# Convolutional feature extractor followed by two attention and expert layers

A Trainium2 kernel in raw Bass, and a series of changes to it. Each change is traced through the code, then its result is given.

The convolution part streams 51200 slots in 25 steps of 2048: SyncE loads windows, TensorE convolves and transposes, ScalarE applies Gelu, VectorE normalises, and Pool raises variances to the power -0.5. Each fp32 activation of act[0] to act[5] is used as a bf16 high part and an fp16 remainder, and column 0 of act[1] and low[1] carries the last column of one step into the next. The second part runs attention and experts: SyncE refills the two halves of gu_raw and d_raw, ScalarE and VectorE split them into high and low weights, and TensorE accumulates in eight PSUM banks. Every order between engines comes from counted semaphores such as halo1, down and d_split, with increments attached to compute instructions and DMAs.

## The inputs

The reference program's inputs, by name, type and shape:

~~~text
x: float32 [64, 4000]
L0_tok_conv_w0: float32 [128, 1, 10]
L0_tok_ln_g0: float32 [128]
L0_tok_ln_b0: float32 [128]
L0_tok_conv_w1: float32 [128, 128, 3]
L0_tok_ln_g1: float32 [128]
L0_tok_ln_b1: float32 [128]
L0_tok_conv_w2: float32 [128, 128, 3]
L0_tok_ln_g2: float32 [128]
L0_tok_ln_b2: float32 [128]
L0_tok_conv_w3: float32 [128, 128, 3]
L0_tok_ln_g3: float32 [128]
L0_tok_ln_b3: float32 [128]
L0_tok_conv_w4: float32 [128, 128, 3]
L0_tok_ln_g4: float32 [128]
L0_tok_ln_b4: float32 [128]
L0_tok_conv_w5: float32 [128, 128, 2]
L0_tok_ln_g5: float32 [128]
L0_tok_ln_b5: float32 [128]
L0_tok_conv_w6: float32 [128, 128, 2]
L0_tok_ln_g6: float32 [128]
L0_tok_ln_b6: float32 [128]
L0_tok_fln_g: float32 [128]
L0_tok_fln_b: float32 [128]
L0_tok_proj_w: float32 [128, 192]
L0_tok_proj_b: float32 [192]
L0_attn_Wqkv: float32 [192, 576]
L0_attn_bqkv: float32 [576]
L0_attn_Wb1: float32 [192, 128]
L0_attn_Wb2: float32 [128, 60]
L0_attn_temperature: float32 [1]
L0_attn_Wproj: float32 [192, 192]
L0_attn_bproj: float32 [192]
L0_attn_ln_w: float32 [192]
L0_attn_ln_b: float32 [192]
L0_attn_mn_w: float32 [16]
L0_attn_mn_b: float32 [16]
L0_ffn_gate_w: float32 [8, 192]
L0_ffn_shared_gate: float32 [2, 768, 192]
L0_ffn_shared_up: float32 [2, 768, 192]
L0_ffn_shared_down: float32 [2, 192, 768]
L0_ffn_routed_gate: float32 [8, 768, 192]
L0_ffn_routed_up: float32 [8, 768, 192]
L0_ffn_routed_down: float32 [8, 192, 768]
L1_attn_w_qkv: float32 [192, 576]
L1_attn_b_qkv: float32 [576]
L1_attn_w_proj: float32 [192, 192]
L1_attn_b_proj: float32 [192]
L1_ffn_moe0_W1: float32 [192, 768]
L1_ffn_moe0_b1: float32 [768]
L1_ffn_moe0_W2: float32 [768, 192]
L1_ffn_moe0_b2: float32 [192]
L1_ffn_A1_W: float32 [5, 192, 768]
L1_ffn_A1_b: float32 [5, 768]
L1_ffn_A2_W: float32 [5, 768, 192]
L1_ffn_A2_b: float32 [5, 192]
L1_ffn_G_W: float32 [6, 192, 2]
L1_ffn_mids: int32 [64]
~~~

## The kernel

This version passes the check below. Parts that the changes do not touch are left out, as marked.

~~~python
from contextlib import ExitStack
import numpy as np
import concourse.bass as bass
from concourse import mybir
F32 = mybir.dt.float32
F16 = mybir.dt.float16
BF16 = mybir.dt.bfloat16
U32 = mybir.dt.uint32
ALU = mybir.AluOpType
ACT = mybir.ActivationFunctionType
AX = mybir.AxisListType.X
P = 128
BATCH = 64
CH = 128
TAPS0, STRIDE0 = 10, 5
SLOTS0 = 800
STREAM0 = BATCH * SLOTS0
GROUPS = 8
FOLD = STREAM0 // GROUPS
WROWS = GROUPS * TAPS0
PIECE = 400
PIECES = FOLD // PIECE
CHUNK = 512
BODY0 = 2048
STEPS = STREAM0 // BODY0
WS = 256.0
EPS = 1e-5
TAPS = [3, 3, 3, 3, 2, 2]
TAP0 = [0, 3, 6, 9, 12, 14]
NTAPS = 16
def conv_tail_chunks():
    out = []
    for layer, tokens in ((3, 6400), (4, 3200), (5, 1600)):
        for c in range(0, tokens, CHUNK):
            n = min(CHUNK, tokens - c)
            out.append((layer, c, [min(P, n - t) for t in range(0, n, P)]))
    for r in range(0, 12, 4):
        out.append((6, r, [BATCH] * 4))
    return out
def build_conv(nc, ctx, sb, ps, sem, t, act6, conv_done):
    scr = t["scratch"]
    act = {0: sb("act0", [P, 1 + BODY0], F32), 1: sb("act1", [P, 1 + BODY0 // 2], F32),
           2: sb("act2", [P, 12802], F32), 3: sb("act3", [P, 6401], F32), 4: sb("act4", [P, 3200], F32),
           5: sb("act5", [P, 1600], F32), 6: act6}
    low = {0: sb("low0", [P, 1 + BODY0], F16), 1: sb("low1", [P, 1 + BODY0 // 2], F16),
           2: sb("low2", [P, 12802], F16), 3: sb("low3", [P, 6401], F16), 4: sb("low4", [P, 3200], F16),
           5: sb("low5", [P, 1600], F16)}
    high = {l: act[l][:, :].bitcast(BF16).rearrange("p (n two) -> p n two", two=2)[:, :, 1] for l in range(6)}
    win = act[2][0:WROWS, 0:FOLD]
    win_hi = low[2][0:WROWS, 0:FOLD]
    win_lo = low[2][0:WROWS, FOLD:2 * FOLD]
    raw = act[3][:, 0:NTAPS * CH].rearrange("p (t n) -> p t n", t=NTAPS)
    raw0 = act[4][0:64, 0:CH]
# ... lines 54 to 82 left out
    names = ["loaded", "loaded2", "cen_ps", "cen_sb", "gram_ps", "gram_sb", "wsplit", "w0split", "gx_ps", "gx_sb", "var_ps",
             "var_sb", "std_sb", "xn_sb", "split_sb", "ch_v", "scr_out", "conv0_ps", "act0_w", "low0_w", "halo0", "halo1",
             "zeroed", "zeroed_p", "expo_set", "tail_y", "tail_var", "tail_rstd", "tail_norm", "tail_z",
             "tail_act", "tail_low", "ch_p"]
# ... lines 87 to 89 left out
    q = {n: {k: sem(f"c_{n}{k}") for k in kinds} for n in
         ["y", "var", "rstd", "norm", "z", "act", "low"]}
    tail = conv_tail_chunks()
    tail_index = {}
    for n, (l, c, sizes) in enumerate(tail):
        tail_index[(l, c)] = n
    def need(n):
        l, c, sizes = tail[n]
        if l == 3:
            return 0
        if l == 6:
            return max(i for i, (ll, cc, ss) in enumerate(tail) if ll == 5) + 1
        end = 2 * (c + sum(sizes)) + (1 if l == 4 else 0)
        return max(i for i, (ll, cc, ss) in enumerate(tail) if ll == l - 1 and cc < end) + 1
    def lhs(l, first, tap, size):
        return [x[:, first + tap:first + tap + 2 * size - 1:2] for x in (high[l - 1], low[l - 1])]
    def sync_prog(sp):
        for dst, src in ((wrep[:, :], t["w0rep"]), (blk[:, :], t["blk"]), (cen[:, :], t["cen"]),
# ... lines 108 to 120 left out
        rows = scr.rearrange("h k n -> (h k) n")
        def load(i, par):
            for h in range(2):
                sp.dma_start(wt[32 * h:32 * h + 20, par, :],
                             rows[:, bass.ds(i * BODY0, BODY0)]).then_inc(s["win_in"][par], 16)
        sp.wait_ge(s["zeroed"], 2)
        load(0, 0)
        load(1, 1)
        with sp.Fori(0, (STEPS - 3) // 2) as j:
            sp.wait_ge(s["conv0_ps"], 8 * j + 4)
            load(2 * j + 2, 0)
            sp.wait_ge(s["conv0_ps"], 8 * j + 8)
            load(2 * j + 3, 1)
        sp.wait_ge(s["conv0_ps"], 4 * (STEPS - 2))
        load(STEPS - 1, 0)
    def pool_prog(pool):
        nc.gpsimd.memset(expo[:, :], -0.5).then_inc(s["expo_set"], 1)
        nc.gpsimd.memset(low[3][:, 6400:6401], 0.0).then_inc(s["zeroed_p"], 1)
        pool.wait_ge(s["expo_set"], 1)
        def power(k, slot, cnt):
            pool.wait_ge(q["var"][k], cnt)
            nc.gpsimd.tensor_tensor(rstd[:, slot, :], var[:, slot, :], expo[:, :], ALU.pow).then_inc(q["rstd"][k], 1)
        def lower(k, l, off, cnt):
            pool.wait_ge(q["act"][k], cnt)
            a = act[l][:, bass.ds(off, CHUNK)]
            nc.gpsimd.tensor_tensor(low[l][:, bass.ds(off, CHUNK)], a, high[l][:, bass.ds(off, CHUNK)],
                                    ALU.subtract).then_inc(q["low"][k], 1)
        def step(i, has_b, has_c, has_y=True):
            if has_y:
                power("A", 0, i + 1)
            if has_b:
                lower("B", 1, 1 + CHUNK, i)
            if has_y:
                power("B", 1, i + 1)
            if has_c:
                lower("C", 2, (i - 2) * CHUNK, i - 1)
            if has_b:
                power("C", 2, i)
                pool.wait_ge(q["y"]["C"], i)
                pool.wait_ge(q["low"]["B"], i)
                nc.gpsimd.tensor_copy(act[1][:, 0:1], act[1][:, CHUNK * 2:CHUNK * 2 + 1]).then_inc(s["halo1"], 1)
                nc.gpsimd.tensor_copy(low[1][:, 0:1], low[1][:, CHUNK * 2:CHUNK * 2 + 1]).then_inc(s["halo1"], 1)
            if has_y:
                lower("A", 1, 1, i + 1)
        step(0, False, False)
        step(1, True, False)
        with pool.Fori(2, STEPS) as i:
            step(i, True, True)
        lower("B", 1, 1 + CHUNK, STEPS)
        lower("C", 2, (STEPS - 2) * CHUNK, STEPS - 1)
        power("C", 2, STEPS)
        lower("C", 2, (STEPS - 1) * CHUNK, STEPS)
        def tail_power(n):
            pool.wait_ge(s["tail_var"], n + 1)
            l, c, sizes = tail[n]
            k, m = len(sizes), sizes[-1]
            nc.gpsimd.tensor_tensor(rstd[0:m, n % 3, 0:k], var[0:m, n % 3, 0:k], expo[0:m, 0:k],
                                    ALU.pow).then_inc(s["tail_rstd"], 1)
        def tail_lower(n):
            l, c, sizes = tail[n]
            pool.wait_ge(s["tail_act"], n + 1)
            if l < 6:
                m = sum(sizes)
                nc.gpsimd.tensor_tensor(low[l][:, c:c + m], act[l][:, c:c + m], high[l][:, c:c + m],
                                        ALU.subtract).then_inc(s["tail_low"], 1)
        for kind, m in tail_schedule:
# ... lines 187 to 200 left out
    def act_prog(a):
# ... lines 202 to 211 left out
        def gelu0(i, half, first):
            for c in range(2):
                a.wait_ge(s["conv0_ps"], 4 * i + (2 * half + c + 1))
                if not first:
                    a.wait_ge(q["y"]["B"], i)
                    if half == 1 and c == 1:
                        a.wait_ge(s["halo0"], 2 * i)
                if first and half == 0 and c == 0:
                    a.wait_ge(s["zeroed"], 4)
                off = 1 + half * 1024 + c * CHUNK
                nc.scalar.activation(act[0][:, off:off + CHUNK], z0[c][:, :], ACT.Gelu,
                                     bias=gb[:, 0, 1:2], scale=1.0 / WS).then_inc(s["act0_w"], 1)
        def gelu(k, slot, l, off, cnt):
            a.wait_ge(q["z"][k], cnt)
            nc.scalar.activation(act[l][:, bass.ds(off, CHUNK)], zb[slot][:, :], ACT.Gelu,
                                 bias=gb[:, l, 1:2], scale=gb[:, l, 0:1]).then_inc(q["act"][k], 1)
        def step(i, has_b, has_c, has_next, first=False):
            if has_b:
                if not first:
                    a.wait_ge(s["halo1"], 2 * (i - 1))
                gelu("B", 1, 1, 1 + CHUNK, i)
            if has_next:
                gelu0(i + 1, 0, False)
            if has_c:
                gelu("C", 2, 2, (i - 2) * CHUNK, i - 1)
            if has_next:
                gelu0(i + 1, 1, False)
            if has_b:
                a.wait_ge(q["y"]["C"], i)
            gelu("A", 0, 1, 1, i + 1)
        gelu0(0, 0, True)
        gelu0(0, 1, True)
        step(0, False, False, True)
        step(1, True, False, True, first=True)
        with a.Fori(2, STEPS - 1) as i:
            step(i, True, True, True)
        step(STEPS - 1, True, True, False)
        a.wait_ge(s["halo1"], 2 * (STEPS - 1))
        gelu("B", 1, 1, 1 + CHUNK, STEPS)
        gelu("C", 2, 2, (STEPS - 2) * CHUNK, STEPS - 1)
        gelu("C", 2, 2, (STEPS - 1) * CHUNK, STEPS)
        for kind, n in tail_schedule:
            if kind == "turn":
                l, c, sizes = tail[n]
                m = sum(sizes)
                a.wait_ge(s["tail_z"], n + 1)
                if l == 6:
                    dst = act[6][:, :].rearrange("p (b r) -> p r b", b=BATCH)[:, c:c + 4, :]
                    src = zb[n % 3][:, 0:m].rearrange("p (r b) -> p r b", r=4)
                else:
                    dst, src = act[l][:, c:c + m], zb[n % 3][:, 0:m]
                nc.scalar.activation(dst, src, ACT.Gelu,
                                     bias=gb[:, l, 1:2], scale=gb[:, l, 0:1]).then_inc(s["tail_act"], 1)
    def pe_prog(pe):
# ... lines 266 to 283 left out
        def conv0(i, half, parity, first=False):
            for c in range(2):
                off = half * 1024 + c * CHUNK
                if not first:
                    pe.wait_ge(s["act0_w"], 4 * i + 2 * half + c - 1)
                elif half == 1:
                    pe.wait_ge(s["act0_w"], c + 1)
                nc.tensor.matmul(z0[c][:, :], w0st[0:52, :], wt[0:52, parity, off:off + CHUNK],
                                 start=True, stop=True).then_inc(s["conv0_ps"], 1)
        def conv(bank, l, firsts, sizes, stops):
            last = None
            for ti, (f, m) in enumerate(zip(firsts, sizes)):
                out = bank[0:m, ti * CH:(ti + 1) * CH]
                n, total = 0, 3 * TAPS[l - 1]
                for tap in range(TAPS[l - 1]):
                    hi, lo = f(tap)
                    w = TAP0[l - 1] + tap
                    for x, y in ((hi, w_hi), (hi, w_lo), (lo, w_hi)):
                        last = nc.tensor.matmul(out, x, y[:, w, :], start=(n == 0), stop=(n == total - 1))
                        n += 1
            return last
        def stream_conv(k, slot, l, off, cnt):
            fs = [lambda tap, o=off + 256 * j: [x[:, o + tap:o + tap + 255:2] for x in (high[l - 1], low[l - 1])]
                  for j in range(4)]
            conv(yb[slot], l, fs, [P] * 4, None).then_inc(q["y"][k], 1)
        def turn(k, slot, cnt, gelu_cnt):
            pe.wait_ge(q["norm"][k], cnt)
            if gelu_cnt is not None:
                pe.wait_ge(q["act"][k], gelu_cnt)
            for j in range(4):
                last = nc.tensor.transpose(zb[slot][:, j * P:(j + 1) * P], yn[:, slot, j, :], ident[:, :])
            last.then_inc(q["z"][k], 1)
        def step(i, has_b, has_c, has_next, parity=0, loads=0, z_used=True):
            pe.wait_ge(s["low0_w"], 4 * i + 2)
            pe.wait_ge(s["act0_w"], 4 * i + 2)
            if has_b:
                pe.wait_ge(s["halo0"], 2 * i)
                pe.wait_ge(q["norm"]["A"], i)
            stream_conv("A", 0, 1, 0, i)
            if has_b:
                turn("B", 1, i, i - 1 if z_used else None)
            pe.wait_ge(s["low0_w"], 4 * i + 4)
            if has_b:
                pe.wait_ge(q["norm"]["B"], i)
            stream_conv("B", 1, 1, 1024, i)
            if has_next:
                pe.wait_ge(s["win_in"][parity], loads)
                conv0(i + 1, 0, parity)
            if has_c:
                turn("C", 2, i - 1, i - 2 if z_used != "c" else None)
            if has_b:
                pe.wait_ge(q["low"]["A"], i)
                pe.wait_ge(q["low"]["B"], i)
                if has_c:
                    pe.wait_ge(s["halo1"], 2 * (i - 1))
                    pe.wait_ge(q["norm"]["C"], i - 1)
                stream_conv("C", 2, 2, 0, i)
            if has_next:
                conv0(i + 1, 1, parity)
            turn("A", 0, i + 1, i if has_b else None)
# ... lines 344 to 359 left out
        turn("C", 2, STEPS - 1, STEPS - 2)
        pe.wait_ge(q["low"]["A"], STEPS)
        pe.wait_ge(q["low"]["B"], STEPS)
        pe.wait_ge(s["halo1"], 2 * (STEPS - 1))
        pe.wait_ge(q["norm"]["C"], STEPS - 1)
        stream_conv("C", 2, 2, 0, STEPS)
        turn("C", 2, STEPS, STEPS - 1)
        pe.wait_ge(q["low"]["C"], STEPS)
        pe.wait_ge(s["zeroed_p"], 1)
        for kind, n in tail_schedule:
            l, c, sizes = tail[n]
            if kind == "conv":
# ... lines 372 to 376 left out
                for ti in range(len(sizes)):
                    if l == 6:
                        fs.append(lambda tap, r=c + ti: [x[:, 2 * r + tap:2 * r + tap + 25 * 63 + 1:25]
                                                         for x in (high[5], low[5])])
                    else:
                        o = 2 * (c + P * ti) + (1 if l == 3 else 0)
                        fs.append(lambda tap, o=o, m=sizes[ti]: [x[:, o + tap:o + tap + 2 * m - 1:2]
                                                              for x in (high[l - 1], low[l - 1])])
                conv(yb[n % 3], l, fs, sizes, None).then_inc(s["tail_y"], 1)
            else:
# ... lines 387 to 394 left out
    def dve_prog(v):
        chain = [0]
        def link(ins):
            chain[0] += 1
            ins.then_inc(s["ch_v"], 1)
            v.wait_ge(s["ch_v"], chain[0])
        nc.vector.memset(eps1[:, :], EPS).then_inc(s["zeroed"], 1)
        nc.vector.memset(wt[:, :, :], 0.0).then_inc(s["zeroed"], 1)
        nc.vector.memset(act[0][:, 0:1], 0.0).then_inc(s["zeroed"], 1)
        nc.vector.memset(low[0][:, 0:1], 0.0).then_inc(s["zeroed"], 1)
        link(nc.vector.memset(act[1][:, 0:1], 0.0))
        link(nc.vector.memset(low[1][:, 0:1], 0.0))
        link(nc.vector.memset(act[2][:, 12800:12802], 0.0))
        link(nc.vector.memset(low[2][:, 12800:12802], 0.0))
        link(nc.vector.memset(act[3][:, 6400:6401], 0.0))
        link(nc.vector.memset(w0st[:, :], 0.0))
# ... lines 411 to 472 left out
        def stream_stats(k, slot, cnt, base):
            v.wait_ge(q["y"][k], cnt)
            stats(yb[slot], slot, [P] * 4, q["var"][k], base)
        def norm(k, slot, cnt, reuse=True):
            v.wait_ge(q["rstd"][k], cnt)
            if reuse:
                v.wait_ge(q["z"][k], cnt - 1)
            nc.vector.tensor_tensor(yn[:, slot, :, :], yb[slot][:, :].rearrange("p (j n) -> p j n", j=4),
                                    rstd[:, slot, :].unsqueeze(2).broadcast_to([P, 4, CH]),
                                    ALU.mult).then_inc(q["norm"][k], 1)
        def low0(i, half):
            for c in range(2):
                v.wait_ge(s["act0_w"], 4 * i + 2 * half + c + 1)
                off = 1 + half * 1024 + c * CHUNK
                nc.vector.tensor_tensor(low[0][:, off:off + CHUNK], act[0][:, off:off + CHUNK],
                                        high[0][:, off:off + CHUNK], ALU.subtract).then_inc(s["low0_w"], 1)
        def step(i, has_b, has_c, has_next, base):
            n = 0
            stream_stats("A", 0, i + 1, base)
            n += 7
            if has_b:
                norm("C", 2, i - 1, has_c != "first") if has_c else None
            stream_stats("B", 1, i + 1, base + 7)
            n += 7
            norm("A", 0, i + 1, has_b)
            if has_next:
                v.wait_ge(s["low0_w"], 4 * i + 4)
                nc.vector.tensor_copy(act[0][:, 0:1], act[0][:, BODY0:BODY0 + 1]).then_inc(s["halo0"], 1)
                nc.vector.tensor_copy(low[0][:, 0:1], low[0][:, BODY0:BODY0 + 1]).then_inc(s["halo0"], 1)
                low0(i + 1, 0)
            norm("B", 1, i + 1, has_b)
            if has_b:
                stream_stats("C", 2, i, base + 14)
                n += 7
            if has_next:
                low0(i + 1, 1)
            return n
# ... lines 510 to 522 left out
        def tail_norm(n):
            l, c, sizes = tail[n]
            k, m = len(sizes), sizes[-1]
            v.wait_ge(s["tail_rstd"], n + 1)
            if n >= 3:
                v.wait_ge(s["tail_z"], n - 2)
            nc.vector.tensor_tensor(yn[0:m, n % 3, 0:k, :], yb[n % 3][0:m, 0:k * CH].rearrange("p (j n) -> p j n", j=k),
                                    rstd[0:m, n % 3, 0:k].unsqueeze(2).broadcast_to([m, k, CH]),
                                    ALU.mult).then_inc(s["tail_norm"], 1)
        pending = None
        for kind, n in tail_schedule:
# ... lines 534 to 541 left out
            elif kind == "turn" and pending == n:
                tail_norm(n)
                pending = None
    return dict(sync=sync_prog, pool=pool_prog, act=act_prog, pe=pe_prog, dve=dve_prog,
                tail=len(tail), s=s, gb=gb)
def conv_inputs(x, inputs):
# ... lines 548 to 554 left out
    return {
        "windows": windows,
        "w0rep": np.tile(w0, (1, GROUPS)),
        "w0rows": np.tile(w0.T, (2, 1)),
# ... lines 559 to 566 left out
D = 192
HD = 96
NTOK = BATCH * 12
TT = NTOK // P
AT = 8
HEADS, DH = 12, 16
EXPERTS = 10
HID = 768
HT = HID // P
HALF = NTOK // 2
SOFT_SCALE = DH ** -0.5
PI_HALF = float(np.float32(np.pi / 2))
def build_rest(nc, sb, banks, sem, t, act6, conv):
    sems = {}
    shared = {}
    def share(family, tags, signals):
        for name, n in signals.items():
            for k, tag in enumerate(tags):
                shared[tag + name] = (family + name, n * k)
# ... lines 586 to 595 left out
    def S(name):
        name = shared.get(name, (name, 0))[0]
        if name not in sems:
            sems[name] = sem("r_" + name)
        return sems[name]
    def upto(name, n):
        return S(name), shared.get(name, (name, 0))[1] + n
# ... lines 603 to 615 left out
    gu_raw = sb("gu_raw", [HD, 2, 2, 2 * HID], F32)
    d_raw = sb("d_raw", [P, 2, HT, D], F32)
    gu_hi = sb("gu_hi", [HD, 2, 2, 2 * HID], F16)
    gu_lo = sb("gu_lo", [HD, 2, 2, 2 * HID], F16)
# ... lines 620 to 629 left out
    mk = [sb(f"mk{i}", [P, TT, 8], F32) for i in range(2)]
    cw = sb("cw", [P, EXPERTS, TT], F32)
    cwc = sb("cwc", [P, 2, TT], F32)
    attn_ctx = ExitStack()
    attn_sb = lambda n, sh, dt: attn_ctx.enter_context(nc.sbuf_tensor(n, sh, dt))
# ... lines 635 to 668 left out
    UP = [(0, (6, 1, 6), None), (1, (0, 1, 2), (0, 1, 2)), (2, (2, 1, 2), (2, 1, 2)), (3, (4, 1, 2), (4, 1, 2)),
          (4, (0, 2, 3), (6, 2, 3)), (5, (1, 2, 3), (7, 2, 3))]
    DOWN = [(0, None, None, None), (1, (6, 1, 2), 1, (0, 1, 2)), (2, (8, 1, 2), 1, (2, 1, 2)),
            (3, (10, 1, 2), 1, (4, 1, 2)), (4, (0, 2, 3), 0, (0, 2, 3)), (5, (1, 2, 3), 0, (1, 2, 3))]
    def rng(r):
        return slice(r[0], r[0] + r[1] * (r[2] - 1) + 1, r[1])
    def sync_prog(sp):
        for n, a in t["small"].items():
            sp.dma_start(small[n][tuple(slice(None) for _ in a.shape)], a).then_inc(S("small_in"), 16)
        def load(dst, src, sig):
            sp.dma_start(dst, src).then_inc(sig, 16)
        load(gu_raw[:, 0, :, :], t["gu"][0], S("gu_in0"))
        load(d_raw[:, 0, :, :], t["dn"][0], S("d_in0"))
        load(gu_raw[:, 1, :, :], t["gu"][1], S("gu_in1"))
        load(d_raw[:, 1, :, :], t["dn"][1], S("d_in1"))
        with sp.Fori(0, EXPERTS // 2 - 1) as i:
            for d in range(2):
                sp.wait_ge(*upto(f"gu_split{d}", 2 * i + 2))
                load(gu_raw[:, d, :, :], t["gu_flat"][bass.ds((2 * i + (2 + d)) * HD, HD), :], S(f"gu_in{d}"))
                sp.wait_ge(*upto(f"d_split{d}", 2 * i + 2))
                load(d_raw[:, d, :, :], t["dn_flat"][bass.ds((2 * i + (2 + d)) * P, P), :], S(f"d_in{d}"))
        for u in range(6):
            d = u % 2
            sp.wait_ge(*upto(f"gu_split{d}", EXPERTS + 2 * (u // 2)))
            load(gu_raw[:, d, :, 0:HID], t["up2"][u], S(f"gu_in{d}"))
            if u < 2:
                sp.wait_ge(*upto(f"d_split{d}", EXPERTS))
                load(d_raw[:, d, :, :], t["dn2"][u], S(f"d_in{d}"))
        for u in range(2, 6):
            d = u % 2
            sp.wait_ge(*upto(f"d_split{d}", EXPERTS + 2 * (u // 2)))
            load(d_raw[:, d, :, :], t["dn2"][u], S(f"d_in{d}"))
        sp.wait_ge(*upto("out_ready", TT))
        sp.dma_start(t["out"], outb[:, :, :]).then_inc(S("out_done"), 16)
        sp.wait_ge(*upto("out_done", 16))
    def pe_prog(pe):
        def mm(out, a, b, start=True, stop=True):
            return nc.tensor.matmul(out, a, b, start=start, stop=stop)
        def to_channels(tag, src, wait):
            for j in range(12):
                hf, tt = j // 6, j % 6
                pe.wait_ge(*upto(wait, tt + 1))
                last = nc.tensor.transpose(banks[j // 4][0:HD, (j % 4) * P:(j % 4 + 1) * P],
                                           src[:, tt, hf * HD:(hf + 1) * HD], ident[:, :])
                if j % 4 == 3:
                    last.then_inc(S(tag + "_T"), 1)
        def proj192(tag, lhs, rhs, bias, waits=None):
            for tt in range(TT):
                out = banks[4 + tt // 2][:, (tt % 2) * D:(tt % 2 + 1) * D]
                parts = lhs(tt)
                for i, (a, b) in enumerate(zip(parts, rhs)):
                    mm(out, a, b, start=(i == 0), stop=False)
                mm(out, one_row[:, :], bias, start=False).then_inc(S(tag + "_mm"), 1)
        pe.wait_ge(conv["s"]["tail_act"], conv["tail"])
# ... lines 723 to 746 left out
        def qkv(tag, w, src, first_free):
            for m in range(4):
                for hf in range(2):
                    n = 2 * m + hf
                    if n >= 2:
                        pe.wait_ge(*upto(tag + "_qkd", n - 1))
                    for kt in range(2):
                        last = mm(banks[n % 2][0:HD, 0:HALF], w[:, kt, m * HD:(m + 1) * HD],
                                  src[:, kt, hf * HALF:(hf + 1) * HALF], kt == 0, kt == 1)
                    last.then_inc(S(tag + "_qk"), 1)
        def vrows(tag, w, bias, src):
            for a in range(AT):
                if a >= 4:
                    pe.wait_ge(*upto(tag + "_vd", a - 3))
                out = banks[2 + a % 4][0:HD, 0:D]
                for kt in range(2):
                    mm(out, src[:, kt, a * HD:(a + 1) * HD], w[:, kt, 2 * D:3 * D], kt == 0, False)
                mm(out, one_row[:, 0:HD], bias[:, 2 * D:3 * D], False).then_inc(S(tag + "_v"), 1)
        qkv("l0", small["Wqkv"], x2T, None)
        pe.wait_ge(*upto("gates", 1))
        vrows("l0", small["Wqkv"], small["bqkv_row"], x2T)
        pe.wait_ge(*upto("l0_vd", AT))
        for n in range(2 * AT + 1):
            if n < 2 * AT:
                a, hf = n // 2, n % 2
                pe.wait_ge(*upto("l0_blk", n + 1))
                if n >= 2:
                    pe.wait_ge(*upto("l0_p", 2 * (n - 1)))
                for g in range(2):
                    mm(banks[2 * (n % 2) + g][0:HD, 0:3 * HD], qk[:, 2 + hf, a * HD:(a + 1) * HD],
                       blkd[:, n % 2, 3 * g:3 * g + 3, :]).then_inc(S("l0_s"), 1)
            if n >= 1:
                m = n - 1
                a, hf = m // 2, m % 2
                pe.wait_ge(*upto("l0_p", 2 * (m + 1)))
                if a >= 2 and hf == 0:
                    pe.wait_ge(*upto("l0_o", a - 1))
                for hd in range(6):
                    c = (hf * 6 + hd) * (DH + 1)
                    last = mm(banks[4 + a % 2][0:HD, c:c + DH + 1], pr[:, m % 2, hd, :], vg[:, a, hf * 6 + hd, :])
                last.then_inc(S("l0_pv"), 1)
        def back(tag):
            for hf in range(2):
                for a in range(AT):
                    last = nc.tensor.transpose(banks[2 * hf + a // 4][0:HD, (a % 4) * HD:(a % 4 + 1) * HD],
                                               oa[:, a, 6 * hf:6 * hf + 6, :], ident[0:HD, 0:HD])
                    if a % 4 == 3:
                        last.then_inc(S(tag), 1)
        pe.wait_ge(*upto("l0_oln", 1))
        back("l0_oT")
        pe.wait_ge(*upto("l0_aT", 4))
        proj192("l0p", lambda tt: [xT[:, kt, tt * P:(tt + 1) * P] for kt in range(2)],
                [small["Wproj"][:, kt, :] for kt in range(2)], small["bproj_row"][:, :])
        to_channels("f0", x_tok, "ln2_ln")
        pe.wait_ge(*upto("f0_xT", 3))
        for tt in range(TT):
            for kt in range(2):
                last = mm(banks[3][:, tt * 8:tt * 8 + 8], xT[:, kt, tt * P:(tt + 1) * P], small["gate_w"][:, kt, :],
                          kt == 0, kt == 1)
        last.then_inc(S("route"), 1)
        pe.wait_ge(*upto("x_lo", 1))
        pe.wait_ge(*upto("route_read", 1))
        def gate_up_unit(i, d, hb, first):
            for j in range(HT):
                cnt = 24 * i + (12 * d + 6 * hb + j)
                if not (first and cnt_is_small(d, hb, j)):
# ... lines 813 to 823 left out
        def cnt_is_small(d, hb, j):
            return 12 * d + 6 * hb + j < 2
        def down_unit(i, d, hb, first):
# ... lines 827 to 830 left out
            for tt in range(3):
                out = banks[4 + 2 * hb + tt // 2][:, (tt % 2) * D:(tt % 2 + 1) * D]
                n = 0
                for j in range(HT):
                    hs = hid_hi[:, hb, j, tt * P:(tt + 1) * P]
                    hl = hid_lo[:, hb, j, tt * P:(tt + 1) * P]
                    for w, x in ((d_hi, hs), (d_hi, hl), (d_lo, hs)):
                        last = mm(out, x, w[:, d, j, :], n == 0, n == 3 * HT - 1)
                        n += 1
                last.then_inc(S("down"), 1)
        def moe_iter(i, first):
            for d in range(2):
                pe.wait_ge(*upto(f"gu_split{d}", 2 * i + 2))
                for hb in range(2):
                    gate_up_unit(i, d, hb, first)
                    if d or hb:
                        pd, ph = (d, 0) if hb else (0, 1)
                        if ph == 0:
                            pe.wait_ge(*upto(f"d_split{pd}", 2 * i + 2))
                        down_unit(i, pd, ph, first)
            down_unit(i, 1, 1, first)
        moe_iter(0, True)
        with pe.Fori(1, EXPERTS // 2) as i:
            moe_iter(i, False)
        pe.wait_ge(*upto("hid_w", HT * 2 * EXPERTS))
        to_channels("a2", x_tok, "ln3_ln")
        pe.wait_ge(*upto("a2_xT", 3))
# ... lines 858 to 890 left out
        pe.wait_ge(*upto("l1_o", AT))
        back("l1_oT")
        pe.wait_ge(*upto("l1_aT", 4))
        proj192("l1p", lambda tt: [xT[:, kt, tt * P:(tt + 1) * P] for kt in range(2)],
# ... lines 895 to 907 left out
        for u, cols, slots in UP:
            d = u % 2
            size = cols[2] * BATCH
            pe.wait_ge(*upto(f"gu_split{d}", EXPERTS + 2 * (u // 2 + 1)))
            for j in range(HT):
                cnt = 6 * u + j
# ... lines 914 to 923 left out
        for u, slots, direction, classes in DOWN:
            d = u % 2
            pe.wait_ge(*upto(f"d_split{d}", EXPERTS + 2 * (u // 2 + 1)))
            if u == 0:
                pe.wait_ge(*upto("up2_low", 6 * len(UP)))
# ... lines 929 to 950 left out
    def act_prog(a):
        act = nc.scalar.activation
        def std(tag):
            a.wait_ge(*upto(tag + "_var", 1))
            act(sdv[:, :], mv[:, :, 1], ACT.Sqrt, bias=eps[:, :]).then_inc(S(tag + "_std"), 1)
        def evac_T(tag, dst):
            flat = dst[:, :, :].rearrange("p k n -> p (k n)")
            for c in range(3):
                a.wait_ge(*upto(tag + "_T", c + 1))
                act(flat[:, c * 512:(c + 1) * 512], banks[c][0:HD, :], ACT.Copy).then_inc(S(tag + "_xT"), 1)
        std("f")
        std("ln0")
# ... lines 963 to 988 left out
        def split_hi(d, cnt, half=False):
            w = HID if half else 2 * HID
            a.wait_ge(*upto(f"gu_in{d}", 16 * cnt))
            act(gu_hi[:, d, :, 0:w], gu_raw[:, d, :, 0:w], ACT.Copy, scale=WS).then_inc(S(f"gu_split{d}"), 1)
            a.wait_ge(*upto(f"d_in{d}", 16 * cnt))
            act(d_hi[:, d, :, :], d_raw[:, d, :, :], ACT.Copy, scale=WS).then_inc(S(f"d_split{d}"), 1)
        def unit(i, d, hb):
            for j in range(HT):
                cnt = 24 * i + (12 * d + 6 * hb + j)
                a.wait_ge(*upto("gu_mm", 2 * cnt + 1))
                if not (type(i) is int and cnt < 2):
                    a.wait_ge(*upto("hid_w", cnt - 1))
                act(sg[:, j % 2, :], banks[2 * (j % 2)][:, 0:HALF], ACT.Silu, scale=1.0 / WS).then_inc(S("silu"), 1)
        def moe_iter(i, last):
            for d in range(2):
                for hb in range(2):
                    unit(i, d, hb)
                    if hb == 0 and not (type(i) is int and i == 0 and d == 0):
                        if d == 0:
                            a.wait_ge(*upto("down", 12 * i))
                            split_hi(1, i + 1)
                        elif not last:
                            a.wait_ge(*upto("down", 12 * i + 6))
                            split_hi(0, i + 2)
        split_hi(0, 1)
# ... lines 1014 to 1020 left out
        for n in range(2 * AT):
# ... lines 1022 to 1025 left out
            for g in range(2):
# ... lines 1027 to 1029 left out
                act(pt[:, n % 2, 3 * g:3 * g + 3, :], banks[6 + g][0:HD, 0:3 * HD].rearrange("p (k n) -> p k n", k=3),
                    ACT.Copy).then_inc(S("l1_pt"), 1)
        std("ln4")
        evac_T("f1", xT)
        a.wait_ge(*upto("gsub", 1))
        act(gl[:, :, :, :], gl[:, :, :, :], ACT.Exp).then_inc(S("gexp"), 1)
        def split_hi2(u):
            d = u % 2
            n = EXPERTS // 2 + u // 2 + 1
            if u >= 2:
                a.wait_ge(*upto("up2_mm", 6 * (u - 1)))
            a.wait_ge(*upto(f"gu_in{d}", 16 * n))
            act(gu_hi[:, d, :, 0:HID], gu_raw[:, d, :, 0:HID], ACT.Copy, scale=WS).then_inc(S(f"gu_split{d}"), 1)
        def split_hi2d(u):
            d = u % 2
            n = EXPERTS // 2 + u // 2 + 1
            if u >= 2:
                a.wait_ge(*upto("dn2_mm", 2 * (u - 1)))
            a.wait_ge(*upto(f"d_in{d}", 16 * n))
            act(d_hi[:, d, :, :], d_raw[:, d, :, :], ACT.Copy, scale=WS).then_inc(S(f"d_split{d}"), 1)
        a.wait_ge(*upto("down", 6 * EXPERTS))
        split_hi2(0)
        split_hi2(1)
# ... lines 1053 to 1067 left out
    def dve_prog(v):
        chain = [0]
        def link(ins):
            chain[0] += 1
            ins.then_inc(S("dve_chain"), 1)
            v.wait_ge(*upto("dve_chain", chain[0]))
# ... lines 1074 to 1088 left out
        def add_h(tag, first=False):
            for i in range(TT):
                v.wait_ge(*upto(tag + "_mm", i // 2 * 2 + 2))
                src = banks[4 + i // 2][:, (i % 2) * D:(i % 2 + 1) * D]
                if first:
                    link(nc.vector.tensor_copy(h[:, i, :], src))
                else:
                    link(tt_(h[:, i, :], src, h[:, i, :], ALU.add))
# ... lines 1097 to 1155 left out
        def spread(n, row, tag, used):
            a, hf = n // 2, n % 2
            if n >= 2:
                v.wait_ge(*upto(used, 2 * (n - 1)))
            tt_(blkd[:, n % 2, :, :], qk[:, row + hf, a * HD:(a + 1) * HD].unsqueeze(1).broadcast_to([HD, 6, HD]),
                hm[:, :].unsqueeze(2).broadcast_to([HD, 6, HD]), ALU.mult).then_inc(S(tag), 1)
# ... lines 1162 to 1222 left out
            link(tt_(mk[k][:, :, :], mk[k][:, :, :], bc(r1[2]), ALU.mult))
        link(tt_(cw[:, 0:8, :], mk[0][:, :, :].rearrange("p t e -> p e t"), mk[1][:, :, :].rearrange("p t e -> p e t"),
                 ALU.add))
        link(nc.vector.memset(cw[:, 8:10, :], 0.5 / WS))
        def split_lo(d, cnt, half=False):
            w = HID if half else 2 * HID
            v.wait_ge(*upto(f"gu_split{d}", 2 * cnt - 1))
            stt(out=gu_lo[:, d, :, 0:w], in0=gu_raw[:, d, :, 0:w], scalar=WS, in1=gu_hi[:, d, :, 0:w], op0=ALU.mult,
                op1=ALU.subtract).then_inc(S(f"gu_split{d}"), 1)
            v.wait_ge(*upto(f"d_split{d}", 2 * cnt - 1))
            stt(out=d_lo[:, d, :, :], in0=d_raw[:, d, :, :], scalar=WS, in1=d_hi[:, d, :, :], op0=ALU.mult,
                op1=ALU.subtract).then_inc(S(f"d_split{d}"), 1)
        def unit(i, d, hb):
            for j in range(HT):
                cnt = 24 * i + (12 * d + 6 * hb + j)
                v.wait_ge(*upto("gu_mm", 2 * cnt + 2))
                v.wait_ge(*upto("silu", cnt + 1))
                stt(out=hid[:, hb, j, :], in0=banks[2 * (j % 2) + 1][:, 0:HALF], scalar=1.0 / WS, in1=sg[:, j % 2, :],
                    op0=ALU.mult, op1=ALU.mult).then_inc(S("hid_w"), 1)
                v.wait_ge(*upto("hid_w", cnt + 1))
                tt_(hid_lo[:, hb, j, :], hid[:, hb, j, :], hid_hi[:, hb, j, :], ALU.subtract).then_inc(S("hid_low"), 1)
        def add(i, d, hb):
            n0 = 12 * i + (6 * d + 3 * hb)
            for k in range(3):
                v.wait_ge(*upto("down", n0 + (2, 2, 3)[k]))
                src = banks[4 + 2 * hb + k // 2][:, (k % 2) * D:(k % 2 + 1) * D]
                tk = 3 * hb + k
                stt(out=h[:, tk, :], in0=src, scalar=cwc[:, d, tk:tk + 1], in1=h[:, tk, :], op0=ALU.mult,
                    op1=ALU.add).then_inc(S("added"), 1)
        def moe_iter(i, last):
            first = type(i) is int and i == 0
            if not first:
                v.wait_ge(*upto("added", 12 * i))
            nc.vector.tensor_copy(cwc[:, :, :], cw[:, bass.ds(2 * i, 2), :]).then_inc(S("cwc"), 1)
            v.wait_ge(*upto("cwc", i + 1))
            for d in range(2):
                for hb in range(2):
                    if not (first and d == 0):
                        v.wait_ge(*upto("down", 12 * i + (6 * d + 3 * hb - 3)))
                    unit(i, d, hb)
                    if hb == 0 and not (first and d == 0):
                        if d == 0:
                            split_lo(1, i + 1)
                        elif not last:
                            split_lo(0, i + 2)
                    if d or hb:
                        add(i, *((d, 0) if hb else (0, 1)))
            add(i, 1, 1)
        split_lo(0, 1)
        split_lo(1, 1)
        moe_iter(0, False)
        with v.Fori(1, EXPERTS // 2 - 1) as i:
            moe_iter(i, False)
        moe_iter(EXPERTS // 2 - 1, True)
        v.wait_ge(*upto("added", 6 * EXPERTS))
        layer_norm("ln3", lambda i: h[:, i, :], lambda i: x_tok[:, i, :])
        for n in range(8):
# ... lines 1280 to 1338 left out
        def split_lo2(u):
            d, cnt = u % 2, EXPERTS // 2 + u // 2 + 1
            v.wait_ge(*upto(f"gu_split{d}", 2 * cnt - 1))
            stt(out=gu_lo[:, d, :, 0:HID], in0=gu_raw[:, d, :, 0:HID], scalar=WS, in1=gu_hi[:, d, :, 0:HID],
                op0=ALU.mult, op1=ALU.subtract).then_inc(S(f"gu_split{d}"), 1)
        def split_lo2d(u):
            d, cnt = u % 2, EXPERTS // 2 + u // 2 + 1
            v.wait_ge(*upto(f"d_split{d}", 2 * cnt - 1))
            stt(out=d_lo[:, d, :, :], in0=d_raw[:, d, :, :], scalar=WS, in1=d_hi[:, d, :, :], op0=ALU.mult,
                op1=ALU.subtract).then_inc(S(f"d_split{d}"), 1)
        split_lo2(0)
        split_lo2(1)
# ... lines 1351 to 1386 left out
    def o_norm0(v, a, link, tt_, ts_):
        v.wait_ge(*upto("l0_pv", 2 * a + 2))
        o = banks[4 + a % 2][0:HD, 0:HEADS * (DH + 1)].rearrange("p (n e) -> p n e", n=HEADS)
        r = rden[:, a * HEADS:(a + 1) * HEADS]
        link(ts_(r, o[:, :, DH], 1e-6, None, ALU.add))
        link(nc.vector.reciprocal(r, r))
        tt_(oa[:, a, :, :], o[:, :, 0:DH], r.unsqueeze(2).broadcast_to([HD, HEADS, DH]),
            ALU.mult).then_inc(S("l0_o"), 1)
    def o_norm1(v, a, link, tt_):
        v.wait_ge(*upto("l1_pv", 2 * a + 2))
        o = banks[4 + a % 2][0:HD, 0:HEADS * (DH + 1)].rearrange("p (n e) -> p n e", n=HEADS)
        r = rden[:, a * HEADS:(a + 1) * HEADS]
        link(nc.vector.reciprocal(r, o[:, :, DH]))
        tt_(oa[:, a, :, :], o[:, :, 0:DH], r.unsqueeze(2).broadcast_to([HD, HEADS, DH]),
            ALU.mult).then_inc(S("l1_o"), 1)
    return dict(sync=sync_prog, act=act_prog, pe=pe_prog, dve=dve_prog)
def halves(w):
    return w.reshape(2, HD, -1).transpose(1, 0, 2)
def rest_inputs(i):
# ... lines 1406 to 1411 left out
    up2 = np.concatenate([i["L1_ffn_moe0_W1"][None], i["L1_ffn_A1_W"]])
    dn2 = np.concatenate([i["L1_ffn_moe0_W2"][None], i["L1_ffn_A2_W"]])
    b1 = np.concatenate([i["L1_ffn_moe0_b1"][None], i["L1_ffn_A1_b"]])
    b2 = np.concatenate([i["L1_ffn_moe0_b2"][None], i["L1_ffn_A2_b"]])
    small = {
# ... lines 1417 to 1423 left out
        "mn": np.stack([np.tile(i["L0_attn_mn_w"], 6), np.tile(i["L0_attn_mn_b"], 6)], -1),
# ... lines 1425 to 1435 left out
    large = {
        "gu": gu.transpose(0, 2, 1).reshape(EXPERTS, 2, HD, 2 * HID).transpose(0, 2, 1, 3),
        "dn": dn.transpose(0, 2, 1).reshape(EXPERTS, HT, P, D).transpose(0, 2, 1, 3),
        "up2": up2.reshape(6, 2, HD, HID).transpose(0, 2, 1, 3),
        "dn2": dn2.reshape(6, HT, P, D).transpose(0, 2, 1, 3),
    }
    return small, large
def build(nc, t, out):
    with ExitStack() as ctx, ExitStack() as conv_ctx:
        sb = lambda n, sh, dt: ctx.enter_context(nc.sbuf_tensor(n, sh, dt))
        conv_sb = lambda n, sh, dt: conv_ctx.enter_context(nc.sbuf_tensor(n, sh, dt))
        sem = lambda n: ctx.enter_context(nc.semaphore(n))
        banks = [ctx.enter_context(nc.psum_tensor(f"bank{i}", [P, 512], F32)) for i in range(8)]
        t["ident"] = sb("ident", [P, P], F32)
        t["scratch"] = nc.dram_tensor("scratch", (2, TAPS0, STREAM0), F16).ap()
# ... lines 1451 to 1459 left out
        def _(sp):
            conv["sync"](sp)
            sp.wait_ge(conv["s"]["tail_act"], conv["tail"])
            rest["sync"](sp)
        @block.gpsimd
        def _(pool):
            conv["pool"](pool)
        @block.scalar
        def _(act):
            conv["act"](act)
            rest["act"](act)
        @block.tensor
        def _(pe):
            conv["pe"](pe)
            rest["pe"](pe)
        @block.vector
        def _(dve):
            conv["dve"](dve)
            dve.wait_ge(conv["s"]["tail_act"], conv["tail"])
            rest["dve"](dve)
def kernel(**inputs):
# ... lines 1481 to 1486 left out
    for group, given in ((t, conv_inputs(inputs["x"], inputs)), (t["small"], small), (t, large)):
        for n, a in given.items():
            a = np.ascontiguousarray(a)
            arrays["in_" + n] = a
            group[n] = nc.dram_tensor("in_" + n, a.shape, mybir.dt.from_np(a.dtype), kind="ExternalInput").ap()
    out = nc.dram_tensor("out", (BATCH, 12, D), F32, kind="ExternalOutput").ap()
# ... lines 1493 to 1496 left out
~~~

## The check

Each version is built for the chip and then run in the instruction-level simulator with its race detector on. The run must end, and the outputs must be finite and agree with the reference within bounds. A version can fail by a data race (a PSUM bank conflict among them), a semaphore race, a deadlock, NaN or inf, wrong values, a read of memory that it has not written, or a refusal by the build. The simulator fills memory that was never written with NaN and refuses most reads of bytes that still belong to an earlier tile.

## Change 1, to the kernel above

~~~diff
--- before.py
+++ after.py
@@ -156,10 +156,6 @@
                 lower("C", 2, (i - 2) * CHUNK, i - 1)
             if has_b:
                 power("C", 2, i)
-                pool.wait_ge(q["y"]["C"], i)
-                pool.wait_ge(q["low"]["B"], i)
-                nc.gpsimd.tensor_copy(act[1][:, 0:1], act[1][:, CHUNK * 2:CHUNK * 2 + 1]).then_inc(s["halo1"], 1)
-                nc.gpsimd.tensor_copy(low[1][:, 0:1], low[1][:, CHUNK * 2:CHUNK * 2 + 1]).then_inc(s["halo1"], 1)
             if has_y:
                 lower("A", 1, 1, i + 1)
         step(0, False, False)
@@ -238,6 +234,9 @@
                 gelu0(i + 1, 1, False)
             if has_b:
                 a.wait_ge(q["y"]["C"], i)
+                a.wait_ge(q["low"]["B"], i)
+                for x in (act[1], low[1]):
+                    nc.scalar.activation(x[:, 0:1], x[:, CHUNK * 2:CHUNK * 2 + 1], ACT.Copy).then_inc(s["halo1"], 1)
             gelu("A", 0, 1, 1, i + 1)
         gelu0(0, 0, True)
         gelu0(0, 1, True)
@@ -785,7 +784,7 @@
                     c = (hf * 6 + hd) * (DH + 1)
                     last = mm(banks[4 + a % 2][0:HD, c:c + DH + 1], pr[:, m % 2, hd, :], vg[:, a, hf * 6 + hd, :])
                 last.then_inc(S("l0_pv"), 1)
-        def back(tag):
+        def back(tag, bank0=0):
             for hf in range(2):
                 for a in range(AT):
                     last = nc.tensor.transpose(banks[2 * hf + a // 4][0:HD, (a % 4) * HD:(a % 4 + 1) * HD],
~~~

The change moves the two halo copies of act[1] and low[1] from pool_prog to the scalar engine's step, and gives back a parameter bank0. Two things are to be checked: whether column 0 is overwritten only after stream_conv("C") has read it and before gelu("B") and lower("B") replace the source column, and whether the scalar engine's wait on q["low"]["B"] can always be met.

stream_conv("C", 2, 2, 0, i) reads columns 0 to 768 + 2 + 254 = 1024, and its last matmul raises q["y"]["C"]. Matmuls complete in program order, as the Trainium skill states under "TensorE: Matmul & The Clock Gate". The scalar engine waits for that count at i before writing column 0, and q["low"]["B"] at i shows column 1024 filled in both buffers. gelu("B") of step i + 1 replaces column 1024 only after halo1 reaches 2 * i, which now counts exactly the scalar engine's two copies per step. lower("B") waits for that gelu's q["act"]["B"]. lower("A"), without Pool's old wait, needs q["act"]["A"] at i + 1, raised behind the scalar engine's wait for q["y"]["C"].

TensorE itself waits for q["low"]["B"] at i before stream_conv("C") of step i. The scalar engine's preceding wait for q["y"]["C"] therefore already implies the added one. Copies for i = 1 to 24 give the 48 that 2 * (STEPS - 1) asks for. The body of back never reads bank0.

Verdict: it passes the check.

Result: the version passed the check.

## Change 2, on top of change 1

~~~diff
--- before.py
+++ after.py
@@ -784,7 +784,7 @@
                     c = (hf * 6 + hd) * (DH + 1)
                     last = mm(banks[4 + a % 2][0:HD, c:c + DH + 1], pr[:, m % 2, hd, :], vg[:, a, hf * 6 + hd, :])
                 last.then_inc(S("l0_pv"), 1)
-        def back(tag, bank0=0):
+        def back(tag):
             for hf in range(2):
                 for a in range(AT):
                     last = nc.tensor.transpose(banks[2 * hf + a // 4][0:HD, (a % 4) * HD:(a % 4 + 1) * HD],
@@ -1243,7 +1243,7 @@
         def add(i, d, hb):
             n0 = 12 * i + (6 * d + 3 * hb)
             for k in range(3):
-                v.wait_ge(*upto("down", n0 + (2, 2, 3)[k]))
+                v.wait_ge(*upto("down", n0 + k + 1))
                 src = banks[4 + 2 * hb + k // 2][:, (k % 2) * D:(k % 2 + 1) * D]
                 tk = 3 * hb + k
                 stt(out=h[:, tk, :], in0=src, scalar=cwc[:, d, tk:tk + 1], in1=h[:, tk, :], op0=ALU.mult,
~~~

The change drops the parameter bank0 from back and makes add wait for down at n0 + k + 1 instead of n0 plus 2, 2 and 3. Two things are to be checked: whether down at n0 + k + 1 marks the end of the group whose columns add reads, and whether no matmul of down_unit writes banks[4 + 2 * hb] while add reads it at k = 0.

down_unit gives each of its three groups tt HT * 3 = 18 matmuls, and `last.then_inc(S("down"), 1)` sits on the 18th. The units run in the order (0, 0), (0, 1), (1, 0), (1, 1) of d and hb, so n0 is the count before a unit and n0 + k + 1 ends group k. The columns that add reads are complete.

Groups 0 and 1 share banks[4 + 2 * hb], in columns 0 to 191 and 192 to 383; group 2 has the next bank. With i, d and hb all 0, add at k = 0 passes at down = 1, and VectorE reads bank 4. The loop has no wait between tt = 0 and tt = 1, so TensorE goes on to write group 1 into that bank on the same 128 partitions. The Trainium skill, under "PSUM — Partial Sum Buffer", says that two engines on one bank and quadrant collide even at disjoint columns. Nothing orders this read against those writes. The body of back does not read bank0, so dropping it changes nothing.

Verdict: it fails with a data race.

Result: the version failed with a data race.

~~~text
PsumBankConflict: PSUM bank conflict (core 0): DVE READ(bank4) and the earlier PE WRITE(bank4) both use PSUM bank 4, partitions 0-31, and nothing orders them: the earlier instruction is PE instruction #4525 and engine DVE is only synchronized with PE instructions through #4507. Two engines may not access one 2048-byte PSUM bank within the same 32-partition quadrant at the same time, reads included and whether or not their bytes overlap (here partitions 0-127 on PE and 0-127 on DVE): the bank is one single-ported RAM per partition and the hardware does not arbitrate. On trn2 the NEFF runs to completion and NRT reports TRAINIUM_NC_ERROR_TYPE_PSUM_COLLISION (NRT_EXEC_COMPLETED_WITH_ERR, code 1004), a colliding read can return corrupted data and a colliding Activation or DVE write is mostly dropped; measured for every pairing of a PE write, an Activation read or write and a DVE read or write in one block, clean across quadrants and across banks. Order the two with a semaphore wait, or put them on different banks. (neuron-cc's scheduler fences such pairs, in a pass concourse does not run; Tile serializes the accesses to each PSUM bank.)
[cut]
~~~

## Change 3, to the kernel above

~~~diff
--- before.py
+++ after.py
@@ -691,11 +691,6 @@
             d = u % 2
             sp.wait_ge(*upto(f"gu_split{d}", EXPERTS + 2 * (u // 2)))
             load(gu_raw[:, d, :, 0:HID], t["up2"][u], S(f"gu_in{d}"))
-            if u < 2:
-                sp.wait_ge(*upto(f"d_split{d}", EXPERTS))
-                load(d_raw[:, d, :, :], t["dn2"][u], S(f"d_in{d}"))
-        for u in range(2, 6):
-            d = u % 2
             sp.wait_ge(*upto(f"d_split{d}", EXPERTS + 2 * (u // 2)))
             load(d_raw[:, d, :, :], t["dn2"][u], S(f"d_in{d}"))
         sp.wait_ge(*upto("out_ready", TT))
~~~

The change merges the two final loops of rest's sync_prog, so each dn2 load into d_raw follows the up2 load of the same u. Two things are to be checked: whether d_split reaches EXPERTS + 2 * (u // 2) without needing a gu_raw load queued behind that wait, and whether each d_raw half is reloaded only after split_hi2d and split_lo2d have read it.

At u = 4 SyncE waits for d_split0 at EXPERTS + 2 * (u // 2) = 14, whose last two increments belong to split_hi2d(2) and split_lo2d(2). split_hi2d(2) first waits for dn2_mm at 2 * (u - 1) = 2, a count that TensorE raises in its DOWN loop. On TensorE the DOWN loop stands after the UP loop, and its u == 0 also needs up2_low at 36, one per block of all six UP units.

UP at u = 5 waits for gu_split1 at 16, which needs split_hi2(5), and that waits for gu_in1 at 16 * 8 = 128. SyncE has issued 1 + 4 + 2 = 7 loads on gu_in1, worth 112. The eighth is the up2 load of u = 5, queued behind the wait for 14. The circle closes: SyncE, ScalarE and TensorE wait for each other.

split_lo2d waits for 2 * cnt - 1, so 14, with cnt = 7, means that both reads of half 0 for u = 2 are over before its reload. That place holds, but the wait is never met and the kernel deadlocks.

Verdict: it deadlocks.

Result: the version deadlocked.

~~~text
DeadlockException: Deadlock detected!
simulate(): machine quiescent with 64 timeline(s) still parked — deadlock:
  core 0 I-1340: parked on SemWait { wait: SyncWait { sync_type: semaphore, id: 159, ant_name: Some("r_gu_in1"), wait_mode: sem_ge_imm, wait_value: Some(128), wait_reg: None }, receive_overhead_ns: 8 }
  core 0 I-1342: parked on DeviceAcquire { device: Engine { engine: Activation, component: WAIT_STAGE }, role: OTHER, parts: DeviceParts { mask: 65535, mode: 0 } }
  core 0 I-1344: parked on DeviceAcquire { device: Engine { engine: Activation, component: WAIT_STAGE }, role: OTHER, parts: DeviceParts { mask: 65535, mode: 0 } }
  core 0 I-1346: parked on DeviceAcquire { device: Engine { engine: Activation, component: WAIT_STAGE }, role: OTHER, parts: DeviceParts { mask: 65535, mode: 0 } }
[cut]
~~~
